# A change to a kernel

A Trainium2 kernel in raw Bass. Each change is traced through the code before it is run; then its result is given, and at the end why.

## The inputs

From the reference program:

~~~python
kernel_name = 'mk_vit_tower_d2_tok_img1024_r4_707bb9'
~~~

The reference program's inputs, by name, type and shape:

~~~text
x: float32 [16, 256, 256, 1]
L0_tok_Wa: float32 [1024, 1]
L0_tok_ba: float32 [1]
L0_tok_Wd1: float32 [3072, 3]
L0_tok_bd1: float32 [3]
L0_tok_Wd2: float32 [12288, 3]
L0_tok_bd2: float32 [3]
L0_tok_Wd3: float32 [49152, 3]
L0_tok_bd3: float32 [3]
L0_attn_Wq: float32 [256, 256]
L0_attn_bq: float32 [256]
L0_attn_Wk: float32 [256, 256]
L0_attn_bk: float32 [256]
L0_attn_Wv: float32 [256, 256]
L0_attn_bv: float32 [256]
L0_ffn_gate_w: float32 [8, 256]
L0_ffn_gate_b: float32 [8]
L0_ffn_w1: float32 [8, 256, 1024]
L0_ffn_b1: float32 [8, 1024]
L0_ffn_w3: float32 [8, 256, 1024]
L0_ffn_b3: float32 [8, 1024]
L0_ffn_w2: float32 [8, 512, 256]
L0_ffn_b2: float32 [8, 256]
L0_ffn_sw1: float32 [256, 1024]
L0_ffn_sb1: float32 [1024]
L0_ffn_sw3: float32 [256, 1024]
L0_ffn_sb3: float32 [1024]
L0_ffn_sw2: float32 [512, 256]
L0_ffn_sb2: float32 [256]
L1_attn_ln1_g: float32 [256]
L1_attn_ln1_b: float32 [256]
L1_attn_ln2_g: float32 [256]
L1_attn_ln2_b: float32 [256]
L1_attn_time_decay: float32 [256]
L1_attn_time_first: float32 [256]
L1_attn_time_mix_k: float32 [256]
L1_attn_time_mix_v: float32 [256]
L1_attn_time_mix_r: float32 [256]
L1_attn_att_Wk: float32 [256, 256]
L1_attn_att_Wv: float32 [256, 256]
L1_attn_att_Wr: float32 [256, 256]
L1_attn_att_Wo: float32 [256, 256]
L1_attn_cm_k: float32 [256]
L1_attn_cm_r: float32 [256]
L1_attn_ffn_Wk: float32 [1024, 256]
L1_attn_ffn_Wr: float32 [256, 256]
L1_attn_ffn_Wv: float32 [256, 1024]
L1_ffn_w_up: float32 [1024, 256]
L1_ffn_w_down: float32 [256, 1024]
~~~

## The kernel

This version passes the check below. Parts that the changes do not touch are left out, as marked.

~~~python
from contextlib import ExitStack
import concourse.bass as bass
from concourse import mybir
F32 = mybir.dt.float32
F32R = mybir.dt.float32r
ALU = mybir.AluOpType
ACT = mybir.ActivationFunctionType
AX = mybir.AxisListType
P = 128
B, S, D = 16, 256, 256
KT = D // P
NT = B * S // P
BT = 4
NB = NT // BT
BLK = BT * P
# ... lines 16 to 19 left out
E, TOPK, I = 8, 2, 512
# ... lines 21 to 31 left out
        self.ident = ctx.enter_context(nc.sbuf_tensor("ident", [P, P], F32))
# ... lines 33 to 57 left out
def split_matmuls(pe, out, weights, moving, first=True, last=True):
# ... lines 59 to 63 left out
        mm = pe.matmul(out, w_lo, m_hi, start=False, stop=(last and k == n - 1))
# ... lines 65 to 69 left out
    def sem(name):
        taken.append(nc.alloc_semaphore(name))
        return taken[-1]
# ... lines 73 to 79 left out
        def sb(name, shape, dt=F32):
            return ctx.enter_context(nc.sbuf_tensor(name, shape, dt))
        sem = stage_semaphores(nc, ctx)
# ... lines 83 to 100 left out
        up = [sb(f"up{n}", [P, ROWS[n] * 2, COLS[n] * 2]) for n in range(3)]
        sums = ctx.enter_context(nc.psum_tensor("sums", [P, NQ * NW], F32))
# ... lines 103 to 115 left out
        s_h = [sem(f"h_loaded{q}") for q in range(NQ)]
# ... lines 117 to 266 left out
def attention_stage(chip, a):
# ... lines 268 to 272 left out
    with ExitStack() as ctx:
        def sb(name, shape, dt=F32):
            return ctx.enter_context(nc.sbuf_tensor(name, shape, dt))
        def ps(name, shape):
            return ctx.enter_context(nc.psum_tensor(name, shape, F32))
        sem = stage_semaphores(nc, ctx)
# ... lines 279 to 287 left out
        ones = sb("ones", [P, P])
# ... lines 289 to 293 left out
        xn = sb("xn", [P, BT, D])
# ... lines 295 to 307 left out
        p_t = ps("p_t", [P, BLK])
# ... lines 309 to 320 left out
        s_xn = sem("xn_ready")
        s_tr = sem("transposed")
# ... lines 323 to 331 left out
        s_sq = sem("squares_ready")
# ... lines 333 to 346 left out
        s_h = sem("h_updated")
        s_nu = sem("nyquist_units")
        with nc.Block() as block:
# ... lines 350 to 374 left out
                def transposes(i):
                    pe.wait_ge(s_xn, BT * (i + 1))
                    for kt in range(KT):
                        pe.wait_ge(s_lo, KT * i + kt)
                        for t in range(BT):
                            mm = pe.transpose(p_t[:, t * P:(t + 1) * P], xn[:, t, kt * P:(kt + 1) * P], chip.ident[:, :])
                        mm.then_inc(s_tr, 1)
# ... lines 382 to 414 left out
            def _(act):
                act.wait_ge(s_var, 1)
                act.activation(rstd[:, :], rstd[:, :], ACT.Sqrt).then_inc(s_std, 1)
                def front(i):
                    for kt in range(KT):
                        act.wait_ge(s_tr, KT * i + kt + 1)
                        act.activation(chip.x_block(chip.x_hi, kt, i), p_t[:, :].rearrange("p (b s) -> p b s", b=BI), ACT.Copy).then_inc(s_hi, 1)
                        act.wait_ge(s_nq, i)
                        act.activation(x_full[:, kt], p_t[:, :], ACT.Copy).then_inc(s_xf, 1)
                def back(i):
                    def squares(n):
# ... lines 426 to 461 left out
            def _(dve):
# ... lines 463 to 481 left out
                def front(i):
                    dve.wait_ge(s_tr, KT * i)
                    for t in range(BT):
                        dve.tensor_scalar(xn[:, t:t + 1], chip.h[:, ds(BT * i + t, 1)], chip.mv[:, ds(BT * i + t, 1), 0], rstd[:, ds(BT * i + t, 1)],
                                          ALU.subtract, ALU.mult).then_inc(s_xn, 1)
                    for kt in range(KT):
                        dve.wait_ge(s_hi, KT * i + kt + 1)
                        dve.wait_ge(s_xf, KT * i + kt + 1)
                        dve.tensor_tensor(chip.x_block(chip.x_lo, kt, i), p_t[:, :].rearrange("p (b s) -> p b s", b=BI),
                                          chip.x_block(chip.x_hi, kt, i).bitcast(F32), ALU.subtract).then_inc(s_lo, 1)
                def back(i):
# ... lines 493 to 579 left out
        def sb(name, shape, dt=F32):
            return ctx.enter_context(nc.sbuf_tensor(name, shape, dt))
# ... lines 582 to 584 left out
def gate_stage(chip, a, route, xn):
    nc = chip.nc
    with ExitStack() as ctx:
        def sb(name, shape, dt=F32):
            return ctx.enter_context(nc.sbuf_tensor(name, shape, dt))
        def ps(name, shape):
            return ctx.enter_context(nc.psum_tensor(name, shape, F32))
        sem = stage_semaphores(nc, ctx)
# ... lines 593 to 598 left out
        before = sb("before", [P, E, E])
        tri = sb("tri_g", [P, P])
        ones = sb("ones_g", [P, P])
# ... lines 602 to 617 left out
        last = sb("last_block", [P, E])
# ... lines 619 to 625 left out
        p_t = [ps(f"p_t_g{k}", [P, BLK]) for k in range(KT)]
# ... lines 627 to 634 left out
        s_xn = sem("g_xn_ready")
        s_keep = sem("g_xn_kept")
        s_xa = sem("g_later_set")
        s_tr = sem("g_transposed")
# ... lines 639 to 655 left out
        with nc.Block() as block:
# ... lines 657 to 664 left out
            def _(pe):
                pe.wait_ge(s_ld, 16 * LOADS)
                pe.wait_ge(s_ready, 1)
                with pe.Fori(0, NB, 1) as i:
                    pe.wait_ge(s_xn, BT * (i + 1))
                    pe.wait_ge(s_lo, KT * i)
                    for kt in range(KT):
                        for t in range(BT):
                            mm = pe.transpose(p_t[kt][:, t * P:(t + 1) * P], xn_blk[:, t, kt * P:(kt + 1) * P], chip.ident[:, :])
# ... lines 674 to 676 left out
                    for t in range(BT):
                        for k in range(KT):
                            mm = pe.matmul(p_g[:, t], x_full[:, k, t * P:(t + 1) * P], w_gate[:, k], start=(k == 0), stop=(k == KT - 1))
# ... lines 680 to 685 left out
                with pe.Fori(0, NB, 1) as i:
                    pe.wait_ge(s_cc, i + 1)
                    pe.wait_ge(s_ck, i)
                    for t in range(BT):
                        mm = pe.transpose(p_c[0:E + 1, t * P:(t + 1) * P], comb_blk[:, t], chip.ident[:, :])
# ... lines 691 to 795 left out
class ExpertBuffers:
    def __init__(self, nc, ctx, tag):
        def sb(name, shape, dt=F32):
            return ctx.enter_context(nc.sbuf_tensor(name + tag, shape, dt))
        def ps(name, shape):
            return ctx.enter_context(nc.psum_tensor(name + tag, shape, F32))
# ... lines 802 to 811 left out
        self.hid_hi = sb("hid_hi", [P, NJ, BLK], F32R)
        self.hid_lo = sb("hid_lo", [P, NJ, BLK], F32R)
        self.p1 = [ps(f"p1_{h}", [P, BLK]) for h in range(2)]
        self.p3 = [ps(f"p3_{h}", [P, BLK]) for h in range(2)]
        self.p_y = ps("p_y", [P, BT, D])
# ... lines 817 to 832 left out
def pe_half(pe, u, s, n, j, hf, weights, x, first=False):
# ... lines 834 to 836 left out
    for q, out in ((2 * hf, u.p1[hf]), (2 * hf + 1, u.p3[hf])):
        mm = split_matmuls(pe, out[:, :], [(u.w13_hi[:, j, k, q * P:(q + 1) * P], u.w13_lo[:, j, k, q * P:(q + 1) * P]) for k in range(KT)], x)
    mm.then_inc(s.ph, 1)
def pe_down(pe, u, s, n, j, weights):
# ... lines 841 to 844 left out
    for t in range(BT):
# ... lines 846 to 848 left out
        mm = pe.matmul(u.p_y[:, t], lo, u.w2_hi[:, j], start=False, stop=(j == NJ - 1), skip_group_check=True)
# ... lines 850 to 862 left out
def dve_inner(dve, u, s, n, j, bias):
    def low(m):
        dve.wait_ge(s.hh, NJ * n + m + 1)
        dve.tensor_tensor(u.hid_lo[:, m], u.hid[:, m % 2], u.hid_hi[:, m].bitcast(F32), ALU.subtract).then_inc(s.hl, 1)
# ... lines 867 to 887 left out
def shared_expert_stage(chip, a, route, xn, slot_x):
    nc = chip.nc
    with ExitStack() as ctx:
        sem = stage_semaphores(nc, ctx)
# ... lines 892 to 897 left out
        with nc.sbuf_tensor("raw_s", [P, KT * 4 * P], F32) as raw, nc.Block() as block:
# ... lines 899 to 932 left out
                def body(i, more):
                    for j in range(1, NJ):
                        pe_half(pe, u, s, i, j, 0, NJ, x(i))
                        pe_half(pe, u, s, i, j, 1, NJ, x(i))
                        pe_down(pe, u, s, i, j - 1, 1)
                    if more:
                        pe_half(pe, u, s, i + 1, 0, 0, NJ, x(i + 1))
                    pe_down(pe, u, s, i, NJ - 1, 1)
                    if more:
                        pe_half(pe, u, s, i + 1, 0, 1, NJ, x(i + 1))
# ... lines 943 to 961 left out
def routed_experts_stage(chip, a, route, slot_x, slot_y):
    nc = chip.nc
    with ExitStack() as ctx:
        def sb(name, shape, dt=F32):
            return ctx.enter_context(nc.sbuf_tensor(name, shape, dt))
        sem = stage_semaphores(nc, ctx)
# ... lines 968 to 973 left out
        x_hi = sb("xs_hi", [P, KT, 2, BLK], F32R)
        x_lo = sb("xs_lo", [P, KT, 2, BLK], F32R)
        y_out = sb("y_out", [P, 2, BT, D])
        p_t = [ctx.enter_context(nc.psum_tensor(f"p_t_r{k}", [P, BLK], F32)) for k in range(KT)]
# ... lines 978 to 983 left out
        s_tr = sem("slots_transposed")
        s_xh = sem("slots_hi_ready")
        s_xl = sem("slots_lo_ready")
        s_y = [sem(f"y_stored{r}") for r in range(2)]
        with nc.Block() as block:
# ... lines 989 to 1035 left out
            def _(pe):
                def x(n):
                    return [(x_hi[:, k, ds(n % 2, 1)], x_lo[:, k, ds(n % 2, 1)]) for k in range(KT)]
                def transposes(n):
                    pe.wait_ge(s_x, 16 * (n + 1))
                    pe.wait_ge(s_xl, KT * n)
                    for kt in range(KT):
                        for t in range(BT):
                            mm = pe.transpose(p_t[kt][:, t * P:(t + 1) * P], x_in[:, t, kt * P:(kt + 1) * P], chip.ident[:, :])
                        mm.then_inc(s_tr, 1)
# ... lines 1046 to 1068 left out
            def _(act):
# ... lines 1070 to 1076 left out
                def rows(n):
                    for kt in range(KT):
                        act.wait_ge(s_tr, KT * n + kt + 1)
                        act.activation(x_hi[:, kt, ds(n % 2, 1)], p_t[kt][:, :].unsqueeze(1), ACT.Copy).then_inc(s_xh, 1)
# ... lines 1081 to 1101 left out
            def _(dve):
                def rows(n):
                    for kt in range(KT):
                        dve.wait_ge(s_xh, KT * n + kt + 1)
                        dve.tensor_tensor(x_lo[:, kt, ds(n % 2, 1)], p_t[kt][:, :].unsqueeze(1), x_hi[:, kt, ds(n % 2, 1)].bitcast(F32),
                                          ALU.subtract).then_inc(s_xl, 1)
# ... lines 1108 to 1125 left out
def combine_stage(chip, route, slot_y):
    nc = chip.nc
    RING = 8
    with ExitStack() as ctx:
        sem = stage_semaphores(nc, ctx)
        rows = ctx.enter_context(nc.sbuf_tensor("expert_rows", [P, RING, TOPK, D], F32))
# ... lines 1132 to 1155 left out
def ring_block(part, kt, i, first=1):
    return part[:, kt, ds(BI * (i % 2), BI), first:first + S]
def by_image(tile):
    return tile.rearrange("p (b s) -> p b s", b=BI)
def time_mix_stage(chip, a, x1, mv1):
# ... lines 1161 to 1163 left out
    with ExitStack() as ctx:
        def sb(name, shape, dt=F32):
            return ctx.enter_context(nc.sbuf_tensor(name, shape, dt))
        def ps(name, shape):
            return ctx.enter_context(nc.psum_tensor(name, shape, F32))
        sem = stage_semaphores(nc, ctx)
        x_hi = sb("xa_hi", [P, KT, 2 * BI, XS], F32R)
        x_lo = sb("xa_lo", [P, KT, 2 * BI, XS], F32R)
# ... lines 1172 to 1184 left out
        with nc.sbuf_tensor("wm_raw", [P, KT, KV, D], F32) as w_raw, nc.sbuf_tensor("wo_raw", [P, KT, D], F32) as wo_raw, \
                nc.sbuf_tensor("wm_f", [P, KT, 2, KV, D], F32) as w_f, nc.Block() as block:
# ... lines 1187 to 1223 left out
        xn = sb("xn1", [P, BT, D])
# ... lines 1225 to 1227 left out
        keep, add = pair("keep", [P, BLK]), pair("add", [P, BLK])
# ... lines 1229 to 1233 left out
        p_t = [ps(f"p_t1_{k}", [P, BLK]) for k in range(KT)]
        p_j = [ps(f"p_j1_{k}", [P, BLK]) for k in range(4)]
        p_y = ps("p_y1", [P, BT, D])
        s_x1 = sem("x1_ready")
        s_xn = sem("xn1_ready")
        s_tr = sem("transposed1")
        s_xa = sem("xa_ready")
        s_xh = sem("xa_hi_ready")
        s_xl = sem("xa_lo_ready")
# ... lines 1243 to 1256 left out
        s_dn = sem("den_ready")
# ... lines 1258 to 1267 left out
        with nc.Block() as block:
            @block.tensor
            def _(pe):
                def transposes(i, first=False):
                    pe.wait_ge(s_xn, BT * (i + 1))
                    if not first:
                        pe.wait_ge(s_xa, KT * i)
                    for kt in range(KT):
                        for t in range(BT):
                            mm = pe.transpose(p_t[kt][:, t * P:(t + 1) * P], xn[:, t, kt * P:(kt + 1) * P], chip.ident[:, :])
                        mm.then_inc(s_tr, 1)
# ... lines 1279 to 1299 left out
                def body(i, first=False, ahead=2):
                    projections(i, (4, 5))
                    if ahead >= 1:
                        projections(i + 1, (0, 1, 2, 3))
                    if ahead >= 2:
                        transposes(i + 2)
                    outputs(i, first)
# ... lines 1307 to 1315 left out
            def _(act):
                def rows(i):
# ... lines 1318 to 1365 left out
            def _(pool):
                def rows(i):
                    for kt in range(KT):
                        pool.wait_ge(s_xh, KT * i + kt + 1)
                        pool.tensor_tensor(ring_block(x_lo, kt, i), by_image(xa[:, kt]), ring_block(x_hi, kt, i).bitcast(F32), ALU.subtract).then_inc(s_xl, 1)
# ... lines 1371 to 1394 left out
            def _(dve):
# ... lines 1396 to 1400 left out
                def rows(i, first=False):
                    if not first:
                        dve.wait_ge(s_tr, KT * i)
                    for t in range(BT):
                        tile = ds(BT * i + t, 1)
                        dve.tensor_scalar(xn[:, t:t + 1], chip.h[:, tile], chip.mv[:, tile, 0], rstd[:, 1, tile], ALU.subtract, ALU.mult).then_inc(s_xn, 1)
                    for t in range(BT):
                        tile = ds(BT * i + t, 1)
                        dve.tensor_scalar(x1[:, tile], chip.h[:, tile], chip.mv[:, tile, 0], rstd[:, 0, tile], ALU.subtract, ALU.mult).then_inc(s_x1, 1)
                def results(i):
                    for t in range(BT):
                        tile = ds(BT * i + t, 1)
                        dve.wait_ge(s_y, BT * i + t // 2 * 2 + 2)
                        dve.tensor_tensor(x1[:, tile], x1[:, tile], p_y[:, t:t + 1], ALU.add).then_inc(s_xu, 1)
                    dve.wait_ge(s_xu, BT * (i + 1))
                    x1_stats.block(dve, x1, mv1, i)
                def body(i, first=False, ahead=2):
# ... lines 1418 to 1448 left out
                    for m in range(KT):
# ... lines 1450 to 1454 left out
                        dve.tensor_tensor(mix[m][:, 0], mix[m][:, 0], mix[m][:, 1], ALU.add).then_inc(s_dn, 1)
# ... lines 1456 to 1461 left out
                    for m in range(KT):
                        base = 2 * (two + m)
                        dve.wait_ge(s_y0, two + m + 1)
                        dve.wait_ge(s_dn, two + m + 1)
# ... lines 1466 to 1471 left out
                rows(0, first=True)
                rows(1)
                body(0, first=True)
                with dve.Fori(1, NB - 2, 1) as i:
# ... lines 1476 to 1478 left out
                results(NB - 1)
                x1_stats.finish(dve)
def channel_mix_stage(chip, a, x1, mv1):
    nc = chip.nc
    NH = 4 * D // P
    with ExitStack() as ctx:
        def sb(name, shape, dt=F32):
            return ctx.enter_context(nc.sbuf_tensor(name, shape, dt))
        def ps(name, shape):
            return ctx.enter_context(nc.psum_tensor(name, shape, F32))
        sem = stage_semaphores(nc, ctx)
# ... lines 1490 to 1502 left out
        with nc.sbuf_tensor("wk_raw", [P, KT, NH * P], F32) as wk_raw, nc.sbuf_tensor("wv_raw", [P, NH, D], F32) as wv_raw, \
                nc.sbuf_tensor("wr_raw", [P, KT, D], F32) as wr_raw, nc.Block() as block:
# ... lines 1505 to 1512 left out
            def _(act):
                act.wait_ge(s_pd, 1)
                act.activation(rstd[:, :], rstd[:, :], ACT.Sqrt).then_inc(s_pa, 1)
                act.wait_ge(s_vec, 64)
                act.activation(wk_hi[:], wk_raw[:], ACT.Copy).then_inc(s_pa, 1)
                act.activation(wv_hi[:], wv_raw[:], ACT.Copy).then_inc(s_pa, 1)
                act.activation(wr_hi[:], wr_raw[:], ACT.Copy).then_inc(s_pa, 1)
# ... lines 1520 to 1530 left out
        xn = sb("xn2", [P, BT, D])
# ... lines 1532 to 1539 left out
        hid_hi = sb("hid2_hi", [P, NH, BLK], F32R)
        hid_lo = sb("hid2_lo", [P, NH, BLK], F32R)
        gate = sb("gate2", [P, BT, D])
        stats = TileStats("h_stats2", sb, sem)
        p_t = [ps(f"p_t2_{k}", [P, BLK]) for k in range(KT)]
        p_u = [ps(f"p_u2_{k}", [P, BLK]) for k in range(2)]
        p_y = ps("p_y2", [P, BT, D])
        p_r = ps("p_r2", [P, BT, D])
        s_xn = sem("xn2_ready")
        s_tr = sem("transposed2")
# ... lines 1550 to 1552 left out
        s_xh = sem("x2_hi_ready")
        s_xl = sem("x2_lo_ready")
# ... lines 1555 to 1558 left out
        s_sq = sem("square_ready")
        s_hh = sem("hid2_hi_ready")
        s_hl = sem("hid2_lo_ready")
        s_dn = [sem(f"down_applied{j}") for j in range(NH)]
        s_hx = sem("h_plus_x1")
        s_ry = sem("gated")
        s_h = sem("h_updated2")
        with nc.Block() as block:
            @block.tensor
            def _(pe):
                def transposes(i):
                    pe.wait_ge(s_xn, BT * (i + 1))
                    for kt in range(KT):
                        for t in range(BT):
                            mm = pe.transpose(p_t[kt][:, t * P:(t + 1) * P], xn[:, t, kt * P:(kt + 1) * P], chip.ident[:, :])
                        mm.then_inc(s_tr, 1)
                def up(i, j, first):
                    if j >= 2 or not first:
                        pe.wait_ge(s_po, NH * i + j - 1)
                    if j == 0:
                        pe.wait_ge(s_xl, 2 * KT * (i + 1))
                    split_matmuls(pe, p_u[j % 2][:, :], [(wk_hi[:, k, j * P:(j + 1) * P], wk_lo[:, k, j * P:(j + 1) * P]) for k in range(KT)],
                                  [(xk_hi[:, k, ds(i % 2, 1)], xk_lo[:, k, ds(i % 2, 1)]) for k in range(KT)]).then_inc(s_up, 1)
                def down(i, j, first=False):
                    pe.wait_ge(s_hl, NH * i + j + 1)
                    if j == 0 and not first:
                        pe.wait_ge(s_ry, BT * i)
                    for t in range(BT):
                        hi, lo = hid_hi[:, j, t * P:(t + 1) * P], hid_lo[:, j, t * P:(t + 1) * P]
                        pe.matmul(p_y[:, t], hi, wv_hi[:, j], start=(j == 0 and t % 2 == 0), stop=False, skip_group_check=True)
                        pe.matmul(p_y[:, t], hi, wv_lo[:, j], start=False, stop=False, skip_group_check=True)
                        mm = pe.matmul(p_y[:, t], lo, wv_hi[:, j], start=False, stop=(j == NH - 1), skip_group_check=True)
                    mm.then_inc(s_dn[j], 1)
                def gates(i, first):
                    if not first:
                        pe.wait_ge(s_g, 2 * i)
                    for t in range(BT):
                        mm = split_matmuls(pe, p_r[:, t], [(xr_hi[:, k, t * P:(t + 1) * P], xr_lo[:, k, t * P:(t + 1) * P]) for k in range(KT)],
                                           [(wr_hi[:, k], wr_lo[:, k]) for k in range(KT)])
                        if t % 2:
                            mm.then_inc(s_r, 1)
                def body(i, first=False, last=False):
                    for j in range(NH):
                        up(i, j, first)
                        if j >= 2:
                            down(i, j - 2, first)
                        elif not first:
                            down(i - 1, NH + j - 2)
                        if j == 1:
                            gates(i, first)
                        if j == 4 and not last:
# ... lines 1610 to 1612 left out
                with pe.Fori(1, NB - 1, 1) as i:
                    body(i)
                body(NB - 1, last=True)
                for j in range(NH - 2, NH):
                    down(NB - 1, j)
            @block.scalar
            def _(act):
                def rows(i, first=False):
                    if not first:
                        act.wait_ge(s_mx, 2 * KT * i)
                    for kt in range(KT):
                        act.wait_ge(s_tr, KT * i + kt + 1)
                        act.activation(xc[:, kt, :, 1:1 + S], by_image(p_t[kt][:, :]), ACT.Identity, bias=vecs[:, kt, 3:4], scale=vecs[:, kt, 2:3]).then_inc(s_xc, 1)
                    act.wait_ge(s_xc, KT * (i + 1))
                    for kt in range(KT):
                        for v in range(2):
                            act.activation(by_image(old[:, v, kt]), xc[:, kt, :, 0:S], ACT.Copy, scale=one_m[:, kt, v:v + 1]).then_inc(s_old, 1)
                def high_parts(i, first=False):
                    if not first:
                        act.wait_ge(s_r, 2 * i)
                    for kt in range(KT):
                        for v in range(2):
                            act.wait_ge(s_mx, 2 * KT * i + 2 * kt + v + 1)
                            dst = xk_hi[:, kt, ds(i % 2, 1)] if v == 0 else xr_hi[:, kt:kt + 1]
                            act.activation(dst, mixed[:, v, kt:kt + 1], ACT.Copy).then_inc(s_xh, 1)
                def gates(i, first):
                    if not first:
                        act.wait_ge(s_h, BT * i)
# ... lines 1641 to 1643 left out
                def high(i, j, first=False):
                    act.wait_ge(s_sq, NH * i + j + 1)
                    if not first:
                        act.wait_ge(s_dn[j], i)
                    act.activation(hid_hi[:, j], sqr[:, j % 2], ACT.Copy).then_inc(s_hh, 1)
                def body(i, first=False, last=False):
                    for j in range(NH):
                        act.wait_ge(s_up, NH * i + j + 1)
                        if j >= 2 or not first:
                            act.wait_ge(s_sq, NH * i + j - 1)
                        act.activation(pos[:, j % 2], p_u[j % 2][:, :], ACT.Relu).then_inc(s_po, 1)
                        if j:
                            high(i, j - 1, first)
                        elif not first:
                            high(i - 1, NH - 1)
                        if j == 3:
                            gates(i, first)
                        if not last:
                            if j == 4:
                                rows(i + 1)
                            if j == 5:
                                high_parts(i + 1)
                rows(0, first=True)
                high_parts(0, first=True)
                body(0, first=True)
                with act.Fori(1, NB - 1, 1) as i:
                    body(i)
                body(NB - 1, last=True)
                high(NB - 1, NH - 1)
            @block.gpsimd
            def _(pool):
                with pool.Fori(0, NB, 1) as i:
                    for kt in range(KT):
                        for v in range(2):
                            pool.wait_ge(s_xh, 2 * KT * i + 2 * kt + v + 1)
                            hi = xk_hi[:, kt, ds(i % 2, 1)] if v == 0 else xr_hi[:, kt:kt + 1]
                            dst = xk_lo[:, kt, ds(i % 2, 1)] if v == 0 else xr_lo[:, kt:kt + 1]
                            pool.tensor_tensor(dst, mixed[:, v, kt:kt + 1], hi.bitcast(F32), ALU.subtract).then_inc(s_xl, 1)
# ... lines 1682 to 1685 left out
            def _(dve):
                def rows(i, first=False):
                    if not first:
                        dve.wait_ge(s_tr, KT * i)
                    for t in range(BT):
                        tile = ds(BT * i + t, 1)
                        dve.tensor_scalar(xn[:, t:t + 1], x1[:, tile], mv1[:, tile, 0], rstd[:, tile], ALU.subtract, ALU.mult).then_inc(s_xn, 1)
                def mixes(i, first=False):
                    if not first:
                        dve.wait_ge(s_xl, 2 * KT * i)
                    for kt in range(KT):
                        for v in range(2):
                            dve.wait_ge(s_old, 2 * KT * i + 2 * kt + v + 1)
                            dve.scalar_tensor_tensor(out=by_image(mixed[:, v, kt]), in0=xc[:, kt, :, 1:1 + S], scalar=vecs[:, kt, v:v + 1],
                                                     in1=by_image(old[:, v, kt]), op0=ALU.mult, op1=ALU.add).then_inc(s_mx, 1)
                def low(i, j):
                    dve.wait_ge(s_hh, NH * i + j + 1)
                    dve.tensor_tensor(hid_lo[:, j], sqr[:, j % 2], hid_hi[:, j].bitcast(F32), ALU.subtract).then_inc(s_hl, 1)
                def results(i):
                    dve.wait_ge(s_g, 2 * (i + 1))
                    dve.wait_ge(s_dn[NH - 1], i + 1)
                    for t in range(BT):
                        dve.tensor_tensor(gate[:, t], gate[:, t], p_y[:, t], ALU.mult).then_inc(s_ry, 1)
                    dve.wait_ge(s_hx, BT * (i + 1))
                    for t in range(BT):
                        h = chip.h[:, ds(BT * i + t, 1)]
                        dve.wait_ge(s_ry, BT * i + t + 1)
                        dve.tensor_tensor(h, h, gate[:, t:t + 1], ALU.add).then_inc(s_h, 1)
                def statistics(i):
                    dve.wait_ge(s_h, BT * (i + 1))
                    stats.block(dve, chip.h, chip.mv, i)
                def body(i, first=False, last=False):
                    for j in range(NH):
                        dve.wait_ge(s_po, NH * i + j + 1)
                        if j >= 2 or not first:
                            dve.wait_ge(s_hl, NH * i + j - 1)
                        dve.tensor_tensor(sqr[:, j % 2], pos[:, j % 2], pos[:, j % 2], ALU.mult).then_inc(s_sq, 1)
                        if j:
                            low(i, j - 1)
                        elif not first:
                            low(i - 1, NH - 1)
                        if j == 1 and not first:
                            results(i - 1)
                        if j == 2 and not last:
                            rows(i + 1)
                        if j == 3 and not first:
                            statistics(i - 1)
                        if j == 4 and not last:
                            mixes(i + 1)
                rows(0, first=True)
                mixes(0, first=True)
                body(0, first=True)
                with dve.Fori(1, NB - 1, 1) as i:
                    body(i)
                body(NB - 1, last=True)
                low(NB - 1, NH - 1)
                results(NB - 1)
                statistics(NB - 1)
                stats.finish(dve)
def ternary_stage(chip, a, out):
# ... lines 1746 to 1751 stand in the diff
        def ps(name, shape):
            return ctx.enter_context(nc.psum_tensor(name, shape, F32))
        sem = stage_semaphores(nc, ctx)
        x_hi = sb("xt_hi", [P, KT, 2 * BI, XS], F32R)
        x_lo = sb("xt_lo", [P, KT, 2 * BI, XS], F32R)
        w_up = sb("w_up", [P, KT, NH * P], F32R)
        w_down = sb("w_down", [P, NH, D], F32R)
        ones = sb("ones3", [P, P])
        root = sb("root", [P, 2, NT])
        scale = sb("scale3", [P, NT])
        s_ld = sem("ternary_loaded")
        s_pd = sem("ternary_prep_dve")
        s_tot = sem("weight_sums")
        s_pa = sem("ternary_prep_act")
        with nc.sbuf_tensor("up_raw", [P, KT, NH * P], F32) as up_raw, nc.sbuf_tensor("down_raw", [P, NH, D], F32) as down_raw, \
                nc.sbuf_tensor("above", [P, KT * NH * P], F32) as above, nc.sbuf_tensor("below", [P, KT * NH * P], F32) as below, \
                nc.sbuf_tensor("abs_sum", [P, 2], F32) as abs_sum, nc.sbuf_tensor("limits", [P, 2, 2], F32) as limits, \
                nc.psum_tensor("total", [P, 2], F32) as total, nc.Block() as block:
            @block.sync
            def _(sp):
                for dst, src in ((up_raw[:], a["w_up"].rearrange("(k p) o -> p k o", p=P)),
                                 (down_raw[:], a["w_down"].rearrange("(k p) o -> p k o", p=P)), (ones[:], a["ones"])):
                    sp.dma_start(dst, src).then_inc(s_ld, 16)
            @block.tensor
            def _(pe):
                pe.wait_ge(s_pd, 2)
                pe.matmul(total[:, :], ones[:, :], abs_sum[:, :], start=True, stop=True).then_inc(s_tot, 1)
            @block.scalar
            def _(act):
                act.wait_ge(s_pa, 1)
                act.activation(root[:], root[:], ACT.Sqrt).then_inc(s_pa, 1)
            @block.vector
            def _(dve):
# ... lines 1785 to 1788 left out
                dve.wait_ge(s_pd, 3)
                dve.tensor_scalar(root[:, 1], chip.mv[:, :, 1], LN_EPS, None, ALU.add).then_inc(s_pa, 1)
                dve.wait_ge(s_pa, 2)
                dve.scalar_tensor_tensor(out=scale[:, :], in0=root[:, 1], scalar=EPS, in1=root[:, 0], op0=ALU.mult, op1=ALU.add).then_inc(s_pd, 1)
                dve.wait_ge(s_pd, 4)
                dve.reciprocal(scale[:, :], scale[:, :]).then_inc(s_pd, 1)
                dve.wait_ge(s_tot, 1)
                half_mean = 0.5 / (D * NH * P)
                dve.tensor_scalar(limits[:, 0], total[:, :], half_mean, None, ALU.mult).then_inc(s_pd, 1)
                dve.tensor_scalar(limits[:, 1], total[:, :], -half_mean, None, ALU.mult).then_inc(s_pd, 1)
                n = 7
                for k, (raw, dst) in enumerate(((up_raw, w_up), (down_raw, w_down))):
                    flat = raw[:].rearrange("p a b -> p (a b)")
                    dve.wait_ge(s_pd, n)
                    dve.tensor_scalar(above[:, :], flat, limits[:, 0, k:k + 1], None, ALU.is_gt).then_inc(s_pd, 1)
                    dve.tensor_scalar(below[:, :], flat, limits[:, 1, k:k + 1], None, ALU.is_lt).then_inc(s_pd, 1)
                    dve.wait_ge(s_pd, n + 2)
# ... lines 1806 to 1819 stand in the diff
        s_xh = sem("x3_hi_ready")
        s_xl = sem("x3_lo_ready")
# ... lines 1822 to 1827 stand in the diff
        s_dn = [sem(f"down3_applied{j}") for j in range(NH)]
        s_rt = sem("rms_ready")
        s_rc = sem("rms_chain")
        s_h = sem("h_updated3")
        s_o = sem("out_stored")
        with nc.Block() as block:
            @block.sync
            def _(sp):
                with sp.Fori(0, NB, 1) as i:
                    sp.wait_ge(s_h, BT * (i + 1))
                    sp.dma_start(out[ds(i * BLK, BLK), :].rearrange("(t p) c -> p t c", p=P), chip.h[:, ds(BT * i, BT)]).then_inc(s_o, 16)
# ... lines 1839 to 1946 stand in the diff
        route = Routing(nc, ctx)
        with nc.sbuf_tensor("x_hi", [P, KT, B, XS], F32R) as chip.x_hi, nc.sbuf_tensor("x_lo", [P, KT, B, XS], F32R) as chip.x_lo:
            wavelet_stage(chip, a["x"], [a["wd_fine"], a["wd_mid"], a["wd_coarse"]], a["wa"], a["wave_bias"], scratch["h_rows"], scratch["slot_x"], a)
            if stop > 0:
                attention_stage(chip, a)
            if stop > 1:
                with nc.sbuf_tensor("xn_rows", [P, NT, D], F32) as xn:
                    gate_stage(chip, a, route, xn)
                    shared_expert_stage(chip, a, route, xn, scratch["slot_x"])
        if stop > 1:
            routed_experts_stage(chip, a, route, scratch["slot_x"], scratch["slot_y"])
            combine_stage(chip, route, scratch["slot_y"])
        if stop > 2:
            with nc.sbuf_tensor("x1", [P, NT, D], F32) as x1, nc.sbuf_tensor("mv1", [P, NT, 2], F32) as mv1:
                time_mix_stage(chip, a, x1, mv1)
                channel_mix_stage(chip, a, x1, mv1)
# ... lines 1963 to 1972 left out
def layout(inputs):
# ... lines 1974 to 1976 left out
    for name, w, rows, cols in (("wd_fine", f["L0_tok_Wd3"], 4, 128), ("wd_mid", f["L0_tok_Wd2"], 2, 64), ("wd_coarse", f["L0_tok_Wd1"], 1, 32)):
        a[name] = w.reshape(3, 32, rows, cols, 3).transpose(1, 4, 0, 2, 3).reshape(32, -1)
# ... lines 1979 to 1983 left out
    a["group"] = np.kron(np.eye(4), np.ones((32, 32))).astype(np.float32)
    a["ident"] = np.eye(P, dtype=np.float32)
# ... lines 1986 to 1995 left out
    a["tri"] = np.triu(np.ones((P, P), np.float32))
    a["ones"] = np.ones((P, P), np.float32)
# ... lines 1998 to 2000 left out
    a["before"] = np.broadcast_to(np.tril(np.ones((E, E), np.float32), -1).reshape(1, -1), (P, E * E))
# ... lines 2002 to 2021 left out
    a["w_down"] = f["L1_ffn_w_down"].T
    return {k: np.ascontiguousarray(v) for k, v in a.items()}
def kernel(stop=9, runner=None, **inputs):
# ... lines 2025 to 2039 left out
    return r.results[0]["out_h"].reshape(B, S, D)
~~~

## The check

Each version is built for the chip and then run in the instruction-level simulator with its race detector on. The run must end, and the outputs must be finite and agree with the reference within bounds. A version can fail by a data race, a semaphore race, a deadlock, NaN or inf, wrong values, a read of memory that it has not written, or a refusal by the build. The simulator fills memory that was never written with NaN and refuses most reads of bytes that still belong to an earlier tile. The race detector takes semaphore waits and drains, with what follows from them, as order. Queue order serves between TensorE's matmuls and transposes, except in the row-tile case below; on another engine it does not order a compute instruction's write after an earlier compute instruction's read, whatever the distance. It also counts as data races, when nothing orders them, two engines on one PSUM bank and 32-partition quadrant, reads included; two matmuls from different row tiles of one tiling mode into one bank and quadrant; and two Pool instructions in which different Q7 cores both read or both write the same 16 partitions, the cores being counted from each operand's start partition. A wait on an engine's compute instruction covers its earlier compute instructions. Most reads of SBUF or PSUM bytes last written under another tensor's name are refused, padding included.

## Change 1, to the kernel above

~~~diff
--- before.py
+++ after.py
@@ -1746,6 +1746,8 @@
     nc = chip.nc
     EPS = 1e-8
     NH = 4 * D // P
+    LAG = 3
+    RING = 4
     with ExitStack() as ctx:
         def sb(name, shape, dt=F32):
             return ctx.enter_context(nc.sbuf_tensor(name, shape, dt))
@@ -1806,14 +1808,15 @@
                     dve.tensor_tensor(dst[:].rearrange("p a b -> p (a b)"), above[:, :], below[:, :], ALU.subtract).then_inc(s_pd, 1)
                     n += 3
         xn = sb("xn3", [P, BT, D])
-        act_out = sb("act_out", [P, 2, BLK])
-        squares = sb("squares", [P, 2, BLK])
+        act_out = sb("act_out", [P, RING, BLK])
+        squares = sb("squares", [P, RING, BLK])
+        acc = sb("squares_sum", [P, BLK])
         hid_hi = sb("hid3_hi", [P, NH, BLK], F32R)
         hid_lo = sb("hid3_lo", [P, NH, BLK], F32R)
         rms = sb("rms", [P, BT])
-        p_t = [ps(f"p_t3_{k}", [P, BLK]) for k in range(KT)]
+        p_t = ps("p_t3", [P, BLK])
         p_u = [ps(f"p_u3_{k}", [P, BLK]) for k in range(2)]
-        p_y = ps("p_y3", [P, BT, D])
+        p_y = [ps(f"p_y3_{n}", [P, BT, D]) for n in range(2)]
         p_s = ps("p_s3", [P, BT])
         s_xn = sem("xn3_ready")
         s_tr = sem("transposed3")
@@ -1822,6 +1825,7 @@
         s_up = sem("up3_projected")
         s_ge = sem("gelu_ready")
         s_sq = sem("gelu_squared")
+        s_ac = sem("squares_added")
         s_hh = sem("hid3_hi_ready")
         s_hl = sem("hid3_lo_ready")
         s_ss = sem("squares_summed")
@@ -1839,108 +1843,175 @@
                 sp.wait_ge(s_o, 16 * NB)
             @block.tensor
             def _(pe):
-                def transposes(i):
-                    pe.wait_ge(s_xn, BT * (i + 1))
-                    pe.wait_ge(s_xl, KT * i)
-                    for kt in range(KT):
-                        for t in range(BT):
-                            mm = pe.transpose(p_t[kt][:, t * P:(t + 1) * P], xn[:, t, kt * P:(kt + 1) * P], chip.ident[:, :])
-                        mm.then_inc(s_tr, 1)
-                def up(i, j):
-                    pe.wait_ge(s_ge, NH * i + max(j - 1, 0))
+                def transposes(i, kt, first=False):
+                    if kt == 0:
+                        pe.wait_ge(s_xn, BT * (i + 1))
+                    if kt or not first:
+                        pe.wait_ge(s_xl, KT * i + kt)
+                    for t in range(BT):
+                        mm = pe.transpose(p_t[:, t * P:(t + 1) * P], xn[:, t, kt * P:(kt + 1) * P], chip.ident[:, :])
+                    mm.then_inc(s_tr, 1)
+                def up(i, j, first):
+                    if j == 0:
+                        pe.wait_ge(s_xl, KT * (i + 1))
+                    if j >= 2 or not first:
+                        pe.wait_ge(s_ge, NH * i + j - 1)
                     for k in range(KT):
                         w = w_up[:, k, j * P:(j + 1) * P]
                         pe.matmul(p_u[j % 2][:, :], w, ring_block(x_hi, k, i), start=(k == 0), stop=False)
                         mm = pe.matmul(p_u[j % 2][:, :], w, ring_block(x_lo, k, i), start=False, stop=(k == KT - 1))
                     mm.then_inc(s_up, 1)
-                def down(i, j):
-                    if j == 0:
+                def down(i, j, parity):
+                    pe.wait_ge(s_hl, NH * i + j + 1)
+                    for t in range(BT):
+                        y = p_y[parity][:, t]
+                        pe.matmul(y, hid_hi[:, j, t * P:(t + 1) * P], w_down[:, j], start=(j == 0 and t % 2 == 0), stop=False, skip_group_check=True)
+                        mm = pe.matmul(y, hid_lo[:, j, t * P:(t + 1) * P], w_down[:, j], start=False, stop=(j == NH - 1), skip_group_check=True)
+                    mm.then_inc(s_dn[j], 1)
+                def sums(i, first=False):
+                    pe.wait_ge(s_ac, (NH - 1) * (i + 1))
+                    if not first:
                         pe.wait_ge(s_rt, i)
-                        pe.wait_ge(s_rc, 3 * i)
-                        pe.wait_ge(s_h, BT * i)
-                    pe.wait_ge(s_sq, NH * i + j + 1)
-                    for t in range(BT):
-                        mm = pe.matmul(p_s[:, t:t + 1], squares[:, j % 2, t * P:(t + 1) * P], ones[:, 0:1],
-                                       start=(j == 0 and t == 0), stop=(j == NH - 1), skip_group_check=True)
+                    for t in range(BT):
+                        mm = pe.matmul(p_s[:, t:t + 1], acc[:, t * P:(t + 1) * P], ones[:, 0:1], start=(t == 0), stop=(t == BT - 1), skip_group_check=True)
                     mm.then_inc(s_ss, 1)
-                    pe.wait_ge(s_hl, NH * i + j + 1)
-                    for t in range(BT):
-                        pe.matmul(p_y[:, t], hid_hi[:, j, t * P:(t + 1) * P], w_down[:, j], start=(j == 0 and t % 2 == 0), stop=False, skip_group_check=True)
-                        mm = pe.matmul(p_y[:, t], hid_lo[:, j, t * P:(t + 1) * P], w_down[:, j], start=False, stop=(j == NH - 1), skip_group_check=True)
-                    mm.then_inc(s_dn[j], 1)
-                def back(i):
-                    pe.wait_ge(s_xl, KT * (i + 1))
-                    up(i, 0)
-                    for j in range(1, NH):
-                        up(i, j)
-                        down(i, j - 1)
-                    down(i, NH - 1)
-                transposes(0)
-                with pe.Fori(0, NB - 1, 1) as i:
-                    transposes(i + 1)
-                    back(i)
-                back(NB - 1)
+                def body(i, parity, first=False, second=False, last=False):
+                    for j in range(NH):
+                        up(i, j, first)
+                        if j == LAG and not first and not second:
+                            pe.wait_ge(s_h, BT * (i - 1))
+                        if j >= LAG:
+                            down(i, j - LAG, parity)
+                        elif not first:
+                            down(i - 1, NH + j - LAG, 1 - parity)
+                        if j == 1 and not last:
+                            transposes(i + 1, 0)
+                        if j == 3 and not last:
+                            transposes(i + 1, 1)
+                        if j == 4 and not first:
+                            sums(i - 1, second)
+                for kt in range(KT):
+                    transposes(0, kt, first=True)
+                body(0, 0, first=True)
+                body(1, 1, second=True)
+                with pe.Fori(1, NB // 2 - 1, 1) as n:
+                    body(2 * n, 0)
+                    body(2 * n + 1, 1)
+                body(NB - 2, 0)
+                body(NB - 1, 1, last=True)
+                for j in range(NH - LAG, NH):
+                    down(NB - 1, j, 1)
+                sums(NB - 1)
             @block.scalar
             def _(act):
-                def front(i):
-                    for kt in range(KT):
-                        act.wait_ge(s_tr, KT * i + kt + 1)
-                        act.activation(ring_block(x_hi, kt, i), by_image(p_t[kt][:, :]), ACT.Copy).then_inc(s_xh, 1)
-                def back(i):
-                    def high(j):
-                        act.wait_ge(s_ge, NH * i + j + 1)
+                def rows(i, kt):
+                    act.wait_ge(s_tr, KT * i + kt + 1)
+                    act.activation(ring_block(x_hi, kt, i), by_image(p_t[:, :]), ACT.Copy).then_inc(s_xh, 1)
+                def high(i, j, first):
+                    act.wait_ge(s_ge, NH * i + j + 1)
+                    if not first:
                         act.wait_ge(s_dn[j], i)
-                        act.activation(hid_hi[:, j], act_out[:, j % 2], ACT.Copy).then_inc(s_hh, 1)
+                    act.activation(hid_hi[:, j], act_out[:, j % RING], ACT.Copy).then_inc(s_hh, 1)
+                def root_mean(i, first=False):
+                    act.wait_ge(s_ss, i + 1)
+                    if not first:
+                        act.wait_ge(s_h, BT * i)
+                    act.activation(rms[:, :], p_s[:, :], ACT.Sqrt, scale=1.0 / (NH * P)).then_inc(s_rt, 1)
+                def body(i, first=False, second=False, last=False):
                     for j in range(NH):
                         act.wait_ge(s_up, NH * i + j + 1)
-                        act.wait_ge(s_hl, NH * i + max(j - 1, 0))
-                        act.wait_ge(s_sq, NH * i + max(j - 1, 0))
-                        act.activation(act_out[:, j % 2], p_u[j % 2][:, :], ACT.Gelu).then_inc(s_ge, 1)
-                        high(j)
-                    act.wait_ge(s_ss, NH * (i + 1))
-                    act.wait_ge(s_h, BT * i)
-                    act.activation(rms[:, :], p_s[:, :], ACT.Sqrt, scale=1.0 / (NH * P)).then_inc(s_rt, 1)
-                front(0)
-                with act.Fori(0, NB - 1, 1) as i:
-                    front(i + 1)
-                    back(i)
-                back(NB - 1)
+                        if j >= RING or not first:
+                            act.wait_ge(s_hl, NH * i + j - RING + 1)
+                            act.wait_ge(s_sq, NH * i + j - RING + 1)
+                        act.activation(act_out[:, j % RING], p_u[j % 2][:, :], ACT.Gelu).then_inc(s_ge, 1)
+                        if j:
+                            high(i, j - 1, first)
+                        elif not first:
+                            high(i - 1, NH - 1, second)
+                        if j == 2 and not last:
+                            rows(i + 1, 0)
+                        if j == 4 and not last:
+                            rows(i + 1, 1)
+                        if j == 5 and not first:
+                            root_mean(i - 1, second)
+                for kt in range(KT):
+                    rows(0, kt)
+                body(0, first=True)
+                body(1, second=True)
+                with act.Fori(2, NB - 1, 1) as i:
+                    body(i)
+                body(NB - 1, last=True)
+                high(NB - 1, NH - 1, False)
+                root_mean(NB - 1)
             @block.gpsimd
             def _(pool):
-                with pool.Fori(0, NB, 1) as i:
-                    for j in range(NH):
-                        pool.wait_ge(s_ge, NH * i + j + 1)
-                        pool.wait_ge(s_ss, NH * i + max(j - 1, 0))
-                        pool.tensor_tensor(squares[:, j % 2], act_out[:, j % 2], act_out[:, j % 2], ALU.mult).then_inc(s_sq, 1)
+                def body(i, first=False):
+                    for j in range(1, NH):
+                        pool.wait_ge(s_sq, NH * i + j + 1)
+                        if j == 1:
+                            if not first:
+                                pool.wait_ge(s_ss, i)
+                            pool.tensor_tensor(acc[:, :], squares[:, 0], squares[:, 1], ALU.add).then_inc(s_ac, 1)
+                        else:
+                            pool.wait_ge(s_ac, (NH - 1) * i + j - 1)
+                            pool.tensor_tensor(acc[:, :], acc[:, :], squares[:, j % RING], ALU.add).then_inc(s_ac, 1)
+                body(0, first=True)
+                with pool.Fori(1, NB, 1) as i:
+                    body(i)
             @block.vector
             def _(dve):
-                def front(i):
-                    dve.wait_ge(s_tr, KT * i)
+                def rows(i, first=False):
+                    if not first:
+                        dve.wait_ge(s_tr, KT * i)
                     for t in range(BT):
                         tile = ds(BT * i + t, 1)
                         dve.tensor_scalar(xn[:, t:t + 1], chip.h[:, tile], chip.mv[:, tile, 0], scale[:, tile], ALU.subtract, ALU.mult).then_inc(s_xn, 1)
-                    for kt in range(KT):
-                        dve.wait_ge(s_xh, KT * i + kt + 1)
-                        dve.tensor_tensor(ring_block(x_lo, kt, i), by_image(p_t[kt][:, :]), ring_block(x_hi, kt, i).bitcast(F32), ALU.subtract).then_inc(s_xl, 1)
-                def back(i):
-                    for j in range(NH):
-                        dve.wait_ge(s_hh, NH * i + j + 1)
-                        dve.tensor_tensor(hid_lo[:, j], act_out[:, j % 2], hid_hi[:, j].bitcast(F32), ALU.subtract).then_inc(s_hl, 1)
+                def rows_low(i, kt):
+                    dve.wait_ge(s_xh, KT * i + kt + 1)
+                    dve.tensor_tensor(ring_block(x_lo, kt, i), by_image(p_t[:, :]), ring_block(x_hi, kt, i).bitcast(F32), ALU.subtract).then_inc(s_xl, 1)
+                def low(i, j):
+                    dve.wait_ge(s_hh, NH * i + j + 1)
+                    dve.tensor_tensor(hid_lo[:, j], act_out[:, j % RING], hid_hi[:, j].bitcast(F32), ALU.subtract).then_inc(s_hl, 1)
+                def results(i, parity):
                     dve.wait_ge(s_rt, i + 1)
                     dve.tensor_scalar(rms[:, :], rms[:, :], EPS, None, ALU.add).then_inc(s_rc, 1)
-                    dve.wait_ge(s_rc, 3 * i + 1)
+                    dve.wait_ge(s_rc, 2 * i + 1)
                     dve.reciprocal(rms[:, :], rms[:, :]).then_inc(s_rc, 1)
-                    dve.wait_ge(s_rc, 3 * i + 2)
+                    dve.wait_ge(s_rc, 2 * i + 2)
                     dve.wait_ge(s_dn[NH - 1], i + 1)
                     for t in range(BT):
                         h = chip.h[:, ds(BT * i + t, 1)]
-                        dve.scalar_tensor_tensor(out=h, in0=p_y[:, t:t + 1], scalar=rms[:, t:t + 1], in1=h, op0=ALU.mult, op1=ALU.add).then_inc(s_h, 1)
-                    dve.engine_nop().then_inc(s_rc, 1)
-                front(0)
-                with dve.Fori(0, NB - 1, 1) as i:
-                    front(i + 1)
-                    back(i)
-                back(NB - 1)
+                        dve.scalar_tensor_tensor(out=h, in0=p_y[parity][:, t:t + 1], scalar=rms[:, t:t + 1], in1=h, op0=ALU.mult, op1=ALU.add).then_inc(s_h, 1)
+                def body(i, parity, first=False, last=False):
+                    for j in range(NH):
+                        dve.wait_ge(s_ge, NH * i + j + 1)
+                        if j >= RING:
+                            dve.wait_ge(s_ac, (NH - 1) * i + j - RING + (j > RING))
+                        elif not first:
+                            dve.wait_ge(s_ac, (NH - 1) * i + j - RING + 1)
+                        dve.tensor_tensor(squares[:, j % RING], act_out[:, j % RING], act_out[:, j % RING], ALU.mult).then_inc(s_sq, 1)
+                        if j:
+                            low(i, j - 1)
+                        elif not first:
+                            low(i - 1, NH - 1)
+                        if j == 0 and not last:
+                            rows(i + 1)
+                        if j == 3 and not last:
+                            rows_low(i + 1, 0)
+                        if j == 5 and not last:
+                            rows_low(i + 1, 1)
+                        if j == 6 and not first:
+                            results(i - 1, 1 - parity)
+                rows(0, first=True)
+                for kt in range(KT):
+                    rows_low(0, kt)
+                body(0, 0, first=True)
+                with dve.Fori(0, NB // 2 - 1, 1) as n:
+                    body(2 * n + 1, 1)
+                    body(2 * n + 2, 0)
+                body(NB - 1, 1, last=True)
+                low(NB - 1, NH - 1)
+                results(NB - 1, 1)
 def build_program(nc, a, out, scratch, stop=9, start=0):
     with ExitStack() as ctx:
         chip = Chip(nc, ctx)
~~~

### Trace

1. Hunks in order.
 - Constants LAG = 3 and RING = 4 are added.
 - `act_out` and `squares` grow from 2 to 4 slots of 512 floats, and `acc` (2 KiB) is new. `p_t` becomes one bank, and `p_y` becomes two tensors of two banks.
 - Semaphore `s_ac` is new.
 - PE: transposes go one kt at a time through one bank. `down` lags by three and alternates parity. `sums` runs once per block over `acc`.
 - ACT: a four-slot Gelu ring, `rows` inside the body, and `root_mean` one block late.
 - Pool: squaring is replaced by accumulation into `acc`.
 - DVE: squares, `low`, `rows_low` and late `results`. The `engine_nop` is gone, and `s_rc` counts 2 per block.

2. Space. PSUM takes p_t 1 + p_u 2 + p_y 4 + p_s (16 bytes) in the eighth bank, so it fits in 8. SBUF grows by 4 + 4 + 2 = 10 KiB. The large tensors here (h 32 KiB, hid 32, weights 16, rings about 16, new buffers 18, xn 4) are far from the limit. Pool touches only `acc` and `squares`, both SBUF, which is legal since GpSimd cannot reach PSUM.

3. Single `p_t` bank. Prologue: kt=0 writes it, and ACT reads it after `s_tr` 1. DVE reads after `s_xh` 1 and raises `s_xl` to 1, and PE kt=1 waits `s_xl, KT * i + kt` = 1. In body(0), j=1, `transposes(1, 0)` waits `s_xl` 2, and at j=3 it waits 3. DVE's `rows_low(1, 0)` at its j=3 gives 3, and that needs ACT's `rows(1, 0)` at j=2. No two engines meet in the bank.

4. `xn` and the x ring. DVE `rows(i + 1)` at j=0 waits `s_tr` KT*(i+1), so both transposes of block i have read `xn`. ACT writing ring half (i+1)%2 waits for `s_tr` of block i+1. That transpose is issued after up(i, 1), hence after all of block i-1's matmuls, and TensorE completes matmuls in program order. Ordered.

5. `act_out`. Gelu at (i, j) overwrites the value of index 8i+j-4. It waits for `s_hl` and `s_sq` at 8i+j-3, which is exactly the count of that index's `low` and square. Index 4 of block 0 waits for 1 and 1. ACT's own read by `high` is implied, because `low` waited `s_hh`. This closes.

6. `squares`, the ring between DVE and Pool. The writer is `dve.tensor_tensor(squares[:, j % RING], ...)`. The reader at j=1 is `pool.tensor_tensor(acc[:, :], squares[:, 0], squares[:, 1], ALU.add).then_inc(s_ac, 1)`, and afterwards each j from 2 to 7 reads slot j%4. The count once Pool has consumed a square is:
 - square 0: 7i+1
 - square 1: 7i+1
 - square 2: 7i+2
 - square 3: 7i+3
 - square 4: 7i+4, and so on to square 7: 7i+7.

 The wait for j ≥ 4 is `(NH - 1) * i + j - RING + (j > RING)`:
 - j=4 overwrites square 0. It needs 7i+1 and gets 7i + 0 + 0 = 7i.
 - j=5 overwrites square 1. It needs 7i+1 and gets 7i+2.
 - j=6 needs 7i+2 and gets 7i+3.
 - j=7 needs 7i+3 and gets 7i+4.

 For j below 4 with i ≥ 1, the wait is 7i+j-3, while square 4+j of the previous block was consumed at 7(i-1)+4+j = 7i+j-3. That is exact. So only j=4 asks for one too few.

7. Does another wait cover j=4? Take block 0. DVE's fifth square waits `s_ge` 5 and `s_ac` 0, the latter met from the start. The largest earlier `s_ac` wait in this block is none. Gelu 4 on ACT waits `s_up` 5, `s_hl` 1 and `s_sq` 1, the last two DVE's own increments. up(0, 4) on PE waits `s_ge` 3, and the downs before it wait `s_hl`. Transposes wait `s_xn` and `s_xl`. None of these comes from Pool. `sums`, the only PE user of `s_ac`, first runs in body(1) at j=4. So Pool's first add, which reads `squares[:, 0]` after `s_sq` 2, has no path to DVE's write of `squares[:, 0]` for j=4.

8. A middle block, i=3. DVE at j=4 waits `s_ac` 21, and its j=3 wait was also 21. Pool's read of slot 0 in block 3 brings 22. PE `sums(2)` waits `s_ac` 21 and so carries nothing of block 3. Pool's own add even waits for `s_ss` 3, which PE raises at its j=4, so it tends to come late. The gap exists in every block, the last included (49 against 50). Could a stale overwrite also spoil values? If DVE gets ahead, Pool would add square 4 in place of square 0. That depends on timing, whereas the missing order does not.

9. Do the larger counts at j=5..7 hang? At j=7 the wait is 7i+4, which needs Pool's j=4 and `s_sq` 8i+5, already given at DVE's j=4. Pool's j=1 needs `s_ss` i from `sums(i - 1)` at PE j=4. Before that, PE needs `s_ge` 8i+3, `s_hl` 8i+2 and `s_xl` 2(i+1)+1, all available by DVE's j=3. No cycle.

10. `acc` and `p_s`. Pool's j=1 overwrites `acc` after `s_ss` i, and later adds chain on `s_ac` 7i+j-1. `sums(i)` waits `s_ac` 7(i+1) and, past the first, `s_rt` i, so ACT has read `p_s`. These hold.

11. `p_y` and `rms`. down(i, 0) at j=3 reuses the parity of block i-2, behind `s_h` 4(i-1), and the first two blocks have no predecessor. down(i-1, 7) is PE's j=2 of block i, ahead of DVE `results(i - 1)` at j=6, which waits `s_dn[7]` i. `root_mean(i)` waits `s_h` 4i, so `rms` has been read. `s_rc` values 2i+1 and 2i+2 match two increments per block. `hid_hi` is guarded by `s_dn[j]` i, and `hid_lo` follows through `s_hh`.

12. Weighing. Everything else traced is ordered and nothing deadlocks. One fault stands: in each block the square at j=4 may overwrite slot 0 before Pool's first add has read it. The detector should meet it in block 0, whatever the schedule, as an unordered DVE write against a Pool read in SBUF. Wrong values would be only a possible later consequence. The forecast is a data race on `squares`.

Verdict before the run: it fails with a data race (chance of passing: 3 in 100).

### Result

The version failed with a data race.

~~~text
RaceCondition: Single-core race (core 0)
WRITE(squares) without proper synchronization with prior op READ(squares) which is Pool instruction #440, but this WRITE is only synchronized with Pool instructions through #439.
Prior Instruction I-9252 :  PL TensorTensor wait:S[gelu_squared]>=2 out=[dt.float32@squares_sum_set:[[512, 128], [1, 512]]] in=[dt.float32@squares_set:[[2048, 128], [1, 512]], dt.float32@squares_set+512:[[2048, 128], [1, 512]]] op=AluOpType.add  update:S[squares_added]++1
Current Instruction I-9362 : DVE TensorTensor wait:S[squares_added]>=0 out=[dt.float32@squares_set:[[2048, 128], [1, 512]]] in=[dt.float32@act_out_set:[[2048, 128], [1, 512]], dt.float32@act_out_set:[[2048, 128], [1, 512]]] op=AluOpType.mult  update:S[gelu_squared]++1
~~~

## Trying a fix

Steps 6 and 7 found this. Prior I-9252 is Pool's j=1 add in block 0 (`gelu_squared` >= 2, Pool #440); current I-9362 is DVE's j=4 square, which waits only for `squares_added` >= 0 and is synchronized with Pool only through #439. It must wait for 7i+1.

~~~diff
--- before.py
+++ after.py
@@ -1987,5 +1987,5 @@
                         dve.wait_ge(s_ge, NH * i + j + 1)
                         if j >= RING:
-                            dve.wait_ge(s_ac, (NH - 1) * i + j - RING + (j > RING))
+                            dve.wait_ge(s_ac, (NH - 1) * i + j - RING + 1)
                         elif not first:
                             dve.wait_ge(s_ac, (NH - 1) * i + j - RING + 1)
~~~

At j=4 the wait becomes 7i+1, Pool's first add of the block; j=5 to 7 keep their counts. The new risk is a cycle: that add needs `s_ss` i from PE `sums(i - 1)`, behind `s_ge` 8i+3, `s_hl` 8i+2 and `s_xl` 2i+3, all supplied before DVE's fifth square. Pool's `s_sq` 8i+2 is also earlier. No space changes; a fault in left-out lines remains possible. Chance of passing: 94 in 100.

The patched version passed the check.

The run confirms the cure: the check passes, and it also bears out the forecast that no cycle arises; it was not run on a chip. At j=4 the count is exactly the one needed. At j=5 to 7 the change's counts stay, one above need, so DVE waits there for one Pool add more than the order requires. No other printed ring wait shows the slip.

## Why change 1 failed

The deciding rule is the check's: DVE's write is ordered after Pool's read only by semaphore waits, drains and what follows from them. The Trainium skill's overview ("Trainium Architecture — The Big Picture") likewise says that the engines run in parallel and synchronize only through semaphores. Before the change Pool wrote `squares`, and its wait `pool.wait_ge(s_ss, NH * i + max(j - 1, 0))` covered PE's last read of the slot.

On a chip the failing version has the same gap: if DVE runs ahead, Pool adds square 4 in place of square 0 and the RMS is wrong. Whether the timing would lose there was not run.

The trace in hindsight. The forecast was right, and by the reported cause. Step 6 decided it by tabling needed against given counts, and step 7 ruled out indirect order for block 0.

Step 4 is false in "hence after all of block i-1's matmuls": `transposes(i + 1, 0)` at j=1 precedes `down(i - 1, 7)` at j=2 and `sums(i - 1)` at j=4. Its conclusion holds: on PE only `up` reads the x ring and every `up` of block i-1 is earlier, while DVE's reads of `x_hi` in `rows_low` for block i-1 are covered by the `s_xl` wait of `up(i - 1, 0)`.

The pass supports the other closings, such as `p_t`, `act_out` and `p_y`. It also bears out step 9: the patched version keeps the larger counts at j=5 to 7, and the run ends.

To carry over. When a ring's consumer takes two slots in its first instruction and one in each later one, table for every slot the semaphore count after its last read, and compare it with the writer's wait at each reuse. A correction term such as `(j > RING)` can be off by one at a single slot.
